# A change to a kernel

A Trainium2 kernel in Tile. Each change is traced through the code before it is run; then its result is given, and at the end why.

## The inputs

The reference program's inputs, by name, type and shape:

~~~text
x: float32 [6250, 48]
src: int32 [200000]
dst: int32 [200000]
edge_attr_16: float32 [200000, 16]
edge_attr_40: float32 [200000, 40]
edge_weight: float32 [200000]
node_type_119: int32 [6250]
node_vec: float32 [6250]
L0_gnn_Wq: float32 [4, 48, 48]
L0_gnn_gq: float32 [4, 48]
L0_gnn_bq: float32 [4, 48]
L0_gnn_Wk: float32 [4, 48, 48]
L0_gnn_gk: float32 [4, 48]
L0_gnn_bk: float32 [4, 48]
L0_gnn_Wm: float32 [4, 48, 48]
L0_gnn_Wu: float32 [4, 96, 48]
L0_gnn_go: float32 [4, 48]
L0_gnn_bo: float32 [4, 48]
L0_gnn_F1W: float32 [40, 48]
L0_gnn_F1b: float32 [48]
L0_gnn_F2W: float32 [48, 48]
L0_gnn_F2b: float32 [48]
L0_gnn_gn: float32 [48]
L0_gnn_bn: float32 [48]
L0_gnn_emb: float32 [119, 32]
L0_gnn_adapt: float32 [32, 32]
L1_gnn_W1: float32 [112, 128]
L1_gnn_b1: float32 [128]
L1_gnn_W2: float32 [128, 128]
L1_gnn_b2: float32 [128]
L1_gnn_W3: float32 [128, 48]
L1_gnn_b3: float32 [48]
~~~

## The kernel

This version passes the check below. Parts that the changes do not touch are left out, as marked.

~~~python
import math
from contextlib import ExitStack
import concourse.bass as bass
import concourse.tile as tile
from concourse import mybir
from concourse._compat import with_exitstack
from concourse.masks import make_identity
F32 = mybir.dt.float32
BF = mybir.dt.bfloat16
I32 = mybir.dt.int32
I16 = mybir.dt.int16
AF = mybir.ActivationFunctionType
OP = mybir.AluOpType
AX = mybir.AxisListType
PSUM = bass.MemoryType.PSUM
DRAM = bass.MemoryType.DRAM
P = 128
N, E, H = 6250, 200000, 48
NB = 49
NP = NB * P
J = 1564
EP = J * P
C = 40
CHUNKS = [(i * C, C) for i in range(38)] + [(1520, 24), (1544, 12), (1556, 8)]
CS = 16
GN = 10
RBF, EF, G, L, NEL = 40, 16, 32, 4, 119
HID = 128
CUT = 6.0
BIG = 1e30
ROUND = 12582912.0
def pj(t):
    return t.rearrange("(p j) w -> p j w", j=J)
def bp(t):
    return t.rearrange("(b p) w -> p b w", p=P)
@with_exitstack
def gnn_kernel(ctx: ExitStack, tc: tile.TileContext, A, out: bass.AP):
    nc = tc.nc
    V, S, T = nc.vector, nc.scalar, nc.tensor
    const = ctx.enter_context(tc.tile_pool(name="const", bufs=1))
    dram = ctx.enter_context(tc.tile_pool(name="dram", bufs=1, space=DRAM))
    edges_in = ExitStack()
    ends_pool = edges_in.enter_context(tc.tile_pool(name="ends", bufs=1))
    ends = {}
    for k, name in (("s", "src"), ("d", "dst")):
        ends[k] = ends_pool.tile([P, J], I32, name=f"ends_{k}")
        (nc.sync if k == "s" else nc.scalar).dma_start(ends[k], A[name].rearrange("(p j) -> p j", j=J))
    ew = ends_pool.tile([P, J], F32, name="ew")
    nc.sync.dma_start(ew, A["edge_weight"].rearrange("(p j) -> p j", j=J))
    Z = 23 * H
    zeros = ends_pool.tile([P, Z], F32, name="zeros")
    V.memset(zeros, 0.0)
    ident = const.tile([P, P], F32, name="ident")
# ... lines 54 to 62 stand in the diff
    ones_pp = const.tile([P, P], F32, name="ones_pp")
    V.memset(ones_pp, 1.0)
    node_i = const.tile([P, NB], I32, name="node_i")
    nc.gpsimd.iota(node_i, pattern=[[P, NB]], base=0, channel_multiplier=1)
    node_f = const.tile([P, NB], F32, name="node_f")
    V.tensor_copy(node_f, node_i)
    def row_of(name, src, w):
        t = const.tile([P, w], F32, name=name)
        nc.sync.dma_start(t, bass.AP(tensor=src.tensor, offset=src.offset, ap=[[0, P], [1, w]]))
        return t
    def copy_of(name, src):
        t = const.tile(list(src.shape), F32, name=name)
        nc.sync.dma_start(t, src)
        return t
    def column_of(name, src, w):
        t = const.tile([w, 1], F32, name=name)
        nc.sync.dma_start(t, src.rearrange("(w o) -> w o", o=1))
        return t
    x = const.tile([P, NB, H], F32, name="x")
    nc.sync.dma_start(x, bp(A["x"]))
# ... lines 83 to 89 stand in the diff
        return bass.AP(tensor=src.tensor, offset=src.offset, ap=[[0, P], [H, L], [1, H]])
    for i, n in enumerate("kq"):
        nc.sync.dma_start(wkq[:, :, i, :], A[f"L0_gnn_W{n}"].rearrange("l w o -> w l o"))
        for m, v in enumerate("gb"):
            nc.sync.dma_start(rows_kq[:, :, m, i, :], as_rows(A[f"L0_gnn_{v}{n}"]))
    for m, v in enumerate("gb"):
# ... lines 96 to 104 stand in the diff
    V.memset(f1w, 0.0)
    f1b = const.tile([2 * H, 1], F32, name="f1b")
    f2 = const.tile([2 * H + 3, 2, H], F32, name="f2")
    V.memset(f2, 0.0)
    for t in range(2):
        nc.sync.dma_start(f1w[t * RA:t * RA + RBF, t * H:(t + 1) * H], A["L0_gnn_F1W"])
        nc.sync.dma_start(f1w[t * RA + RBF:(t + 1) * RA, 2 * H + t:2 * H + t + 1], ones_pp[0:1, 0:1])
        nc.sync.dma_start(f1b[t * H:(t + 1) * H, :], A["L0_gnn_F1b"].rearrange("(w o) -> w o", o=1))
        nc.sync.dma_start(f2[t * H:(t + 1) * H, t, :], A["L0_gnn_F2W"])
        nc.sync.dma_start(f2[2 * H + t:2 * H + t + 1, t, :], ones_pp[0:1, 0:H])
        nc.sync.dma_start(f2[2 * H + 2:2 * H + 3, t, :], A["L0_gnn_F2b"].rearrange("(o w) -> o w", o=1))
    w1, w2, w3 = (copy_of(f"w{i}", A[f"L1_gnn_W{i}"]) for i in (1, 2, 3))
    b1, b2 = (column_of(f"b{i}", A[f"L1_gnn_b{i}"], HID) for i in (1, 2))
    W0 = H + G + 1
    WS, WD = 3 + RBF + W0, 3 + EF
    rows_a = dram.tile([EP, RA], F32, name="rows_a")
    seed = dram.tile([EP + NP, W0], F32, name="seed")
    JC = 40
    steps = dram.tile([P, JC], F32, name="steps")
    dst_steps = dram.tile([P * JC, JC], F32, name="dst_steps")
    rows = {k: dram.tile([EP, w], F32, name=f"rows_{k}") for k, w in (("s", WS), ("d", WD))}
    keyrow = dram.tile([J, P], I16, name="keyrow")
    lorow = dram.tile([J, P], BF, name="lorow")
    spread = {k: dram.tile([EP + NP, H], F32, name=f"spread_{k}") for k in "sd"}
    state0 = dram.tile([EP + 1, H + 1], F32, name="state0")
    state_a = dram.tile([EP + 1, H + 2], F32, name="state_a")
    state_h = dram.tile([EP + 1, H], F32, name="state_h")
    far0 = dram.tile([NP + P, H + 1], F32, name="far0")
    far_a = dram.tile([NP + P, H + 2], F32, name="far_a")
    far_h = dram.tile([NP + P, H], F32, name="far_h")
    tab0 = dram.tile([NP, W0], F32, name="tab0")
    tab_kv = dram.tile([NP, 2 * H + 1], F32, name="tab_kv")
    tab_q = dram.tile([NP, H], F32, name="tab_q")
# ... lines 138 to 146 left out
    em = ends_pool.tile([P, NB, H], F32, name="em")
    V.memset(em, 0.0)
    def cleared(table, queue, n=17):
        w = table.shape[1]
        i = Z // w
        while EP // P % i:
            i -= 1
        q = EP // P // i // n
        v = table[0:EP, :].rearrange("(c q p i) w -> p c q (i w)", c=n, q=q, i=i)
        for c in range(n):
            tc.keep_in_program_order(queue.dma_start(v[:, c], zeros[:, None, :i * w].to_broadcast([P, q, i * w])))
            yield
    lowest = ends_pool.tile([P, NB], F32, name="lowest")
    V.memset(lowest, -BIG)
    def no_far_sums():
        for far, st, w in ((far0, state0, H + 1), (far_a, state_a, H + 1), (far_h, state_h, H)):
            tc.keep_in_program_order(nc.sync.dma_start(far[0:NP, 0:w].rearrange("(p b) w -> p b w", b=NB),
                                                       zeros[:, None, :w].to_broadcast([P, NB, w])))
            nc.sync.dma_start(st[EP:EP + 1, 0:w], zeros[0:1, :w])
            yield
        nc.sync.dma_start(far_a[0:NP, H + 1:].rearrange("(p b) w -> p b w", b=NB), lowest[:, :, None])
        nc.sync.dma_start(state_a[EP:EP + 1, H + 1:], lowest[0:1, 0:1])
        yield
    def by_columns(pool, wid, w, name, cols=C, **kw):
        return pool.tile([P, cols, w], F32, name=name, **kw)[:, :wid, :]
    def by_features(pool, w, wid, name, cols=C, **kw):
        t = pool.tile([P, w, cols], F32, name=name, **kw)
        return t.rearrange("p f c -> p (f c)")[:, :w * wid].rearrange("p (f c) -> p f c", c=wid)
    def blocks(n=4, start=0, end=NB):
        for b0 in range(start, end, n):
            yield b0, min(n, end - b0)
    def turned(pool, psum, v, b0, nb, w, name, bufs, ps_bufs):
        ps = psum.tile([P, 4, P], F32, name="turn_ps", bufs=ps_bufs)
        for i in range(nb):
            tc.keep_in_program_order(T.transpose(ps[:w, i, :], v[:, b0 + i, :], ident))
        t = pool.tile([w, 4, P], F32, name=name, bufs=bufs)
        S.copy(t[:, :nb, :], ps[:w, :nb, :])
        return t
    def spread_rows(k, src, b0=0, nb=NB):
        for b in range(b0, b0 + nb):
            scatter(spread[k][:], start_at[k][:, b:b + 1], src[:, b - b0, :], f"spread_{k}")
    FG = 12
    def in_psum(psum, src, name):
        t = psum.tile([P, C], F32, name=name)[:, :src.shape[1]]
        S.copy(t, src)
        return t
    def factors(pool, name, fg=FG, cols=C):
# ... lines 194 to 196 left out
        def put(c, v):
# ... lines 198 to 202 left out
            S.copy(u[:, :, 1:], v[:, None, 1:].to_broadcast([P, fg, wid - 1]))
            return t
        return put
    def runs(psum, dst, fac, first, before_, w, put, fg=FG, cols=C):
        wid = dst.shape[2]
        flat = dst.rearrange("p f c -> p (f c)")
        for f0 in range(0, w, fg):
# ... lines 210 to 212 left out
            if before_ is not None:
                V.scalar_tensor_tensor(v[:, :n, 0], before_[:, f0:f0 + n], first, v[:, :n, 0],
                                       op0=OP.mult, op1=OP.add)
            V.tensor_tensor_scan(flat[:, f0 * wid:(f0 + n) * wid], fac[:, :n * wid],
                                 v.rearrange("p f c -> p (f c)")[:, :n * wid], 0.0, OP.mult, OP.add)
# ... lines 218 to 225 left out
    def copied(src):
        return lambda v, f0, n: S.copy(v, by_feature(src[:, :, f0:f0 + n]))
    cnt, start_at, end_at = {}, {}, {}
    for k in "sd":
        for d, name, dt in ((cnt, "cnt", F32), (start_at, "start_at", I32), (end_at, "end_at", I32)):
            d[k] = const.tile([P, NB], dt, name=f"{name}_{k}")
    AHEAD = 4
    NS = 4
    def one_hots(pool, rows_, lo, hi, j0, n, full):
        ol = pool.tile([P, full, P], BF, name="ol", bufs=2)[:, :n, :]
        V.tensor_tensor(ol, lo[:, j0:j0 + n, None].to_broadcast([P, n, P]),
                        rows_[:, None, :].to_broadcast([P, n, P]), op=OP.is_equal)
        oh = pool.tile([P, full, NB], BF, name="oh", bufs=2)[:, :n, :]
        V.tensor_tensor(oh, hi[:, j0:j0 + n, None].to_broadcast([P, n, NB]),
                        rows_[:, None, :NB].to_broadcast([P, n, NB]), op=OP.is_equal)
        return ol, oh
    def counted(pool, hist, rows_, lo, hi, ns, B):
        for j0 in range(0, J, B):
            n = min(B, J - j0)
            ol, oh = one_hots(pool, rows_, lo, hi, j0, n, B)
            for b in range(n):
                T.matmul(hist[:, b % ns, :NB], ol[:, b, :], oh[:, b, :],
                         start=(j0 + b < ns), stop=(j0 + b >= J - ns))
            yield
    def places(k, pool, psum, hist, ns, bases):
        of = pool.tile([P, ns, NB], F32, name="of")
# ... lines 252 to 257 left out
        T.matmul(earlier[:, :NB], before, n, start=True, stop=True)
# ... lines 259 to 261 left out
        T.matmul(total[:, :NB], ones_pp, n, start=True, stop=True)
# ... lines 263 to 265 left out
        V.tensor_tensor_scan(st, ones_pp[:, :NB], tot[:, :NB], 0.0, OP.mult, OP.add)
# ... lines 267 to 272 left out
    def run_ends(k, pool, st):
        f = pool.tile([P, 5, NB], F32, name="f")
        en, has, t, u, c = (f[:, i, :] for i in range(5))
        V.scalar_tensor_tensor(en, cnt[k], -1.0, st, op0=OP.add, op1=OP.add)
        V.tensor_scalar(has, cnt[k], 0.0, None, op0=OP.is_gt)
# ... lines 278 to 281 left out
        V.tensor_scalar(u, node_f, float(EP), None, op0=OP.add)
        choose(c, st, u, has)
        V.tensor_copy(start_at[k], c)
        V.memset(u, float(EP))
        choose(c, en, u, has)
        V.tensor_copy(end_at[k], c)
    def ranked(k, pool, big, psum, consts, lo, hi, key, keyrow, lorow, bases, pos):
        B = 8
        hs_ps = psum.tile([P, NS, NB], F32, name="hs_ps", bufs=1)
        T.matmul(hs_ps, ident, bases, start=True, stop=True)
        for j0 in range(0, J, B):
# ... lines 293 to 303 left out
            for b0 in range(0, n, NS):
                hs = big.tile([P, NS, NB], F32, name="hs")
                tc.keep_in_program_order(S.copy(hs, hs_ps[:, :, :NB]))
                for b in range(NS):
                    T.matmul(g[:, b0 + b, :], olt[:, b0 + b, :], hs[:, b, :], start=True, stop=True)
                for b in range(NS):
                    T.matmul(hs_ps[:, b, :NB], ol[:, b0 + b, :], oh[:, b0 + b, :], start=False, stop=True,
                             skip_group_check=True)
            up = big.tile([P, B], F32, name="up")[:, :n]
            same = big.tile([P, P], F32, name="same")
            for b in range(n):
                V.scalar_tensor_tensor(same, krow[:, b, :], key[:, j0 + b:j0 + b + 1], consts[:, 1],
                                       op0=OP.is_equal, op1=OP.mult, accum_out=up[:, b:b + 1])
            pick = big.tile([P, B, NB], F32, name="pick")[:, :n, :]
            V.tensor_mul(pick, oh, g)
            at = big.tile([P, B], F32, name="at")[:, :n]
            V.tensor_reduce(at, pick, AX.X, OP.add)
            V.tensor_add(pos[:, j0:j0 + n], at, up)
            yield
    def digits(pool, key, scratch):
        t = scratch.tile([P, J], I32, name="scratch")
        both = []
        for name, op, v in (("lo", OP.bitwise_and, P - 1), ("hi", OP.arith_shift_right, 7)):
# ... lines 327 to 329 left out
            both.append(d)
        return both
    def payload(pool, k, j0, attr, ends, ew):
        wid = min(CS, J - j0)
        s = slice(j0, j0 + wid)
        a = by_columns(pool, wid, attr.shape[1], f"a_{k}", CS)
        tc.keep_in_program_order(nc.sync.dma_start(a, pj(attr)[:, s, :]))
        r = by_columns(pool, wid, rows[k].shape[1], f"r_{k}", CS, bufs=3)
        tc.keep_in_program_order(S.copy(r[:, :, 3:3 + attr.shape[1]], a))
        S.copy(r[:, :, 0], ends[k][:, s])
        S.copy(r[:, :, 1], ends["d" if k == "s" else "s"][:, s])
        S.copy(r[:, :, 2], ew[:, s])
        return r
    def sort(k, attr, ends, ew, early=None, behind=None, more=None, beside=None):
        with tc.tile_pool(name=f"sort_{k}", bufs=1) as sp:
# ... lines 345 to 347 left out
            with tc.tile_pool(name=f"sort_hist_{k}", bufs=1) as hp, \
                    tc.tile_pool(name=f"sort_ps_{k}", bufs=1, space=PSUM) as psum:
                def as_rows():
                    for v, rows_ in ((key, keyrow), (lof, lorow)):
                        for j0 in range(0, J, P):
                            n = min(P, J - j0)
                            ps = psum.tile([P, P], F32, name="row_ps", bufs=1)
                            T.transpose(ps[:n, :], v[:, j0:j0 + n], ident)
                            t = hp.tile([P, P], rows_.dtype, name=f"row_{rows_.dtype}", bufs=4)
                            S.copy(t[:n, :], ps[:n, :])
# ... lines 358 to 361 left out
                V.tensor_copy(row_ps, row_i)
                lof = hp.tile([P, J], F32, name="lof")
                turn, first = as_rows(), early(sp, hp, psum) if early else iter(())
                for i, _ in enumerate(counted(hp, hist, row_ps, lo, hi, NS, 16)):
# ... lines 366 to 370 left out
                    next(first, None)
                for _ in (*turn, *first):
# ... lines 373 to 376 left out
            pos = sp.tile([P, J], I32, name="scratch")
            with tc.tile_pool(name=f"sort_io_{k}", bufs=2) as io, \
                    tc.tile_pool(name=f"rank_ps_{k}", bufs=1, space=PSUM) as psum, \
                    tc.tile_pool(name=f"rank_ps2_{k}", bufs=2, space=PSUM) as psum2:
                consts = psum.tile([P, 2, P], F32, name="consts")
                V.tensor_copy(consts[:, 0], row_i)
                V.tensor_scalar(consts[:, 1], rel_i, 0.0, None, op0=OP.is_lt)
# ... lines 384 to 390 left out
                for _ in range(AHEAD):
# ... lines 392 to 402 left out
                for _ in beside_:
                    pass
    fall_i = ends_pool.tile([P, 1], I32, name="fall_i")
    nsd = ends_pool.tile([P, J], F32, name="nsd")
    logm = const.tile([P, NB], F32, name="logm")
    t0 = ends_pool.tile([P, NB, W0], F32, name="t0")
    def shift(pool, by):
        t = pool.tile([P, P], F32, name=f"shift{by}", bufs=1)
        V.tensor_scalar(t, rel_i, float(-by), None, op0=OP.is_equal)
        return t
    def dst_order(pool, psum):
# ... lines 414 to 417 left out
        V.tensor_scalar(edge[:, 0:1], node_f[:, 0:1], float(P - 1), float(NP), op0=OP.is_equal, op1=OP.mult)
        V.tensor_scalar(edge[:, 1:2], node_f[:, 0:1], 0.0, -1.0, op0=OP.is_equal, op1=OP.mult)
        ps = psum.tile([P, P], F32, name="small_ps", bufs=1)
        T.matmul(ps[:, 0:1], shift(pool, 1), ends_of[:, 0:1], start=True, stop=True)
        T.matmul(ps[:, 1:2], shift(pool, -1), ends_of[:, 1:2], start=True, stop=True)
# ... lines 423 to 427 left out
        V.tensor_reduce(fall, nsd, AX.X, OP.max)
        ps = psum.tile([P, P], F32, name="small_ps", bufs=1)
        T.matmul(ps[:, 0:1], ones_pp, fall, start=True, stop=True)
# ... lines 431 to 434 left out
        V.tensor_scalar(nsd, nsd, fall, None, op0=OP.mult)
    def dst_runs(pool, psum):
# ... lines 437 to 443 left out
        ps = psum.tile([P, P], F32, name="small_ps", bufs=1)
        T.transpose(ps, df[:, 0:1].to_broadcast([P, P]), ident)
# ... lines 446 to 448 left out
        for b0 in range(0, NB, 7):
            t = pool.tile([P, 7, P], BF, name="less")
            V.tensor_tensor(t, firsts[:, None, :].to_broadcast([P, 7, P]),
                            node_f[:, b0:b0 + 7, None].to_broadcast([P, 7, P]), op=OP.is_lt)
            V.tensor_reduce(n[:, 0, b0:b0 + 7], t, AX.X, OP.add)
        at = pool.tile([P, NB], I32, name="at")
        got = pool.tile([P, NB, JC], F32, name="got")
        def below(i, table):
            V.tensor_scalar(n[:, i - 1], n[:, i - 1], -1.0, 0.0, op0=OP.add, op1=OP.max)
            if i == 2:
                V.scalar_tensor_tensor(n[:, 1], n[:, 0], float(JC), n[:, 1], op0=OP.mult, op1=OP.add)
            V.tensor_copy(at, n[:, i - 1])
            for b in range(NB):
                gather(got[:, b, :], table[:], at[:, b:b + 1])
            yield
            tc.keep_in_program_order(
                V.tensor_tensor(got, got, node_f[:, :, None].to_broadcast([P, NB, JC]), op=OP.is_lt))
            V.tensor_reduce(n[:, i], got, AX.X, OP.add)
# ... lines 467 to 469 left out
        V.memset(st[:, NB:], float(EP))
        V.scalar_tensor_tensor(st[:, :NB], n[:, 1], float(JC), n[:, 2], op0=OP.mult, op1=OP.add)
        V.scalar_tensor_tensor(st[:, :NB], n[:, 0], float(J - JC * JC), st[:, :NB], op0=OP.mult, op1=OP.add)
        ps = psum.tile([P, P], F32, name="small_ps", bufs=1)
        T.matmul(ps[:, :NB], shift(pool, 1), st[:, :NB], start=True, stop=False)
        T.matmul(ps[:, :NB], shift(pool, 1 - P), st[:, 1:], start=False, stop=True)
        V.tensor_sub(cnt["d"], ps[:, :NB], st[:, :NB])
        run_ends("d", pool, st[:, :NB])
    def node_table(pool, psum):
        V.tensor_mul(t0[:, :, 0:H], x, mult[:, :, None].to_broadcast([P, NB, H]))
        S.copy(t0[:, :, W0 - 1], mult)
        both = pool.tile([NEL, 2, G], F32, name="both")
        nc.sync.dma_start(both[:, 0], A["L0_gnn_emb"])
        ps = psum.tile([P, P], F32, name="small_ps", bufs=1)
        T.transpose(ps[:G, :NEL], both[:, 0], ident[:NEL, :NEL])
        turned_ = pool.tile([G, NEL], F32, name="emb_t")
        S.copy(turned_, ps[:G, :NEL])
        ps = psum.tile([P, P], F32, name="small_ps", bufs=1)
        T.matmul(ps[:NEL, :G], turned_, adapt, start=True, stop=True)
        S.copy(both[:, 1], ps[:NEL, :G])
        types = A["node_type_119"]
        for b0 in range(0, NB, 7):
            yield
            z = pool.tile([P, 7, P], I32, name="types", bufs=2)
            nc.sync.dma_start(z, bass.AP(tensor=types.tensor, offset=types.offset + b0 * P, ap=[[0, P], [1, 7 * P]]))
            is_type = pool.tile([P, 7, P], F32, name="is_type", bufs=2)
            V.tensor_scalar(is_type, z, node_f[:, 0:1], None, op0=OP.is_equal)
            ps = psum.tile([P, 7, 2, G], F32, name="emb_ps", bufs=1)
            for i in range(7):
                T.matmul(ps[:, i], is_type[:NEL, i, :], both, start=True, stop=True)
            S.copy(em[:, b0:b0 + 7, 0:G], ps[:, :, 0])
            S.copy(t0[:, b0:b0 + 7, H:H + G], ps[:, :, 1])
# ... lines 502 to 519 stand in the diff
        next(search)
        for _ in cleared(seed, nc.sync):
            pass
        yield
        dst_order(hp, psum)
        for _ in range(22):
            yield
        next(search)
        yield from node_table(hp, psum)
        for _ in range(18):
            yield
        next(search, None)
        for b in range(NB):
            scatter(seed[:], start_at["d"][:, b:b + 1], t0[:, b, :], "seed")
        weight_products(psum)
    def whole_seed():
        unsorted = nc.values_load(fall_i[0:1, 0:1], min_val=0, max_val=P)
        with tc.If(unsorted > 0), tc.tile_pool(name="whole_seed", bufs=2) as pool:
            for j0 in range(0, J, CS):
                t = by_columns(pool, min(CS, J - j0), W0, "t", CS)
                for j in range(t.shape[1]):
                    gather(t[:, j, :], tab0[:], ends["d"][:, j0 + j:j0 + j + 1])
                nc.sync.dma_start(pj(seed[0:EP, :])[:, j0:j0 + t.shape[1], :], t)
    SG = 27
    def expanded(pool, psum):
        fac = factors(pool, "fac", SG, CS)
        first = pool.tile([P, 1, W0], F32, name="first", bufs=1)
        gather(first[:, 0, :], tab0[:], ends["d"][:, 0:1])
        before = [first[:, 0, :]]
        def rest(j0, r):
            wid = r.shape[1]
            t = by_columns(pool, wid, W0, "seeds", CS)
            tc.keep_in_program_order(nc.sync.dma_start(t, pj(seed[0:EP, :])[:, j0:j0 + wid, :]))
            fac_, x0 = fac(j0 // CS, nsd[:, j0:j0 + wid]), 3 + RBF
            for f0 in range(0, W0, SG):
# ... lines 555 to 557 left out
                S.copy(r[:, :, x0 + f0:x0 + f0 + SG], by_column(f))
            before[0] = r[:, wid - 1, x0:]
        return rest
    def beside(pool):
        def clear():
            yield from cleared(spread["s"], nc.sync)
            yield from no_far_sums()
            yield from cleared(spread["d"], nc.sync)
        zero = clear()
        for i in range(-(-J // 8)):
            if 8 * i % CS == 0:
                r = payload(pool, "d", 8 * i, A["edge_attr_16"], ends, ew)
                nc.scalar.dma_start(pj(rows["d"][:])[:, 8 * i:8 * i + r.shape[1], :], r)
            if i % 5 == 4:
                next(zero, None)
            if i == 120:
                spread_rows("s", em)
            yield
    sort("s", A["edge_attr_40"], ends, ew, early, whole_seed, expanded, beside)
    unsorted = nc.values_load(fall_i[0:1, 0:1], min_val=0, max_val=P)
    with tc.If(unsorted > 0):
        sort("d", A["edge_attr_16"], ends, ew)
    edges_in.close()
    node = ctx.enter_context(tc.tile_pool(name="node", bufs=1))
    def numbers(name, g):
        return node.tile([P, 2 * GN], F32, name=name)[:, :g]
    def scratch(n):
        return node.tile([P, GN, H], F32, name="scratch", bufs=2)[:, :n, :]
    def layernorm(v, n):
        m = numbers("ln_m", n)
        V.tensor_reduce(m, v, AX.X, OP.add)
        V.tensor_scalar(m, m, 1.0 / H, None, op0=OP.mult)
        V.tensor_tensor(v, v, m[:, :, None].to_broadcast([P, n, H]), op=OP.subtract)
        sq = scratch(n)
        S.activation(sq, v, AF.Square)
        var = numbers("ln_var", n)
        V.tensor_reduce(var, sq, AX.X, OP.add)
        r = rsqrt_var(var, n)
        V.tensor_mul(v, v, r[:, :, None].to_broadcast([P, n, H]))
    def rsqrt_var(var, g):
        V.tensor_scalar(var, var, 1.0 / H, 1e-5, op0=OP.mult, op1=OP.add)
        return rsqrt(numbers("rs_r", g), numbers("rs_t", g), var)
    def rsqrt(r, t, var):
# ... lines 601 to 604 left out
        V.tensor_scalar(t, t, -0.5, 1.5, op0=OP.mult, op1=OP.add)
        V.tensor_mul(r, r, t)
        return r
    def affine(v, n, g, b):
        V.tensor_mul(v, v, g[:, None, :].to_broadcast([P, n, H]))
        V.tensor_add(v, v, b[:, None, :].to_broadcast([P, n, H]))
    def between(k, state, far_tab, w, *steps):
        own, far = (node.tile([P, NB * (H + 2)], F32, name=name)[:, :NB * w].rearrange("p (b w) -> p b w", w=w)
                    for name in ("own", "far"))
        for b in range(NB):
            if b == GN // 2:
# ... lines 616 to 620 left out
        groups = list(blocks(GN))
# ... lines 622 to 627 left out
    rd2 = const.tile([P, NB], F32, name="rd2")
    rd3 = const.tile([P, NB], F32, name="rd3")
    rcd = const.tile([P, NB], F32, name="rcd")
    def per_node(v, b0, n):
        return v[:, b0:b0 + n, None].to_broadcast([P, n, H])
    def degrees():
        d, t = (node.tile([P, NB], F32, name=f"deg{i}") for i in range(2))
        for rd, op in ((rd2, OP.max), (rd3, OP.add)):
# ... lines 636 to 640 left out
    ns = const.tile([P, J], F32, name="ns")
    other = const.tile([P, J], I32, name="other")
    seg0 = const.tile([P, 1], I32, name="seg0")
    far_at = const.tile([P, 1], I32, name="far_at")
    cont = const.tile([P, P], F32, name="cont")
    thru = const.tile([P, P], F32, name="thru")
    def segments_begin(k, pool):
        prev = pool.tile([P, 1], F32, name="seg_prev", bufs=1)
        V.memset(prev, -1.0)
        nc.sync.dma_start(prev[1:P, :], pj(rows[k][:])[0:P - 1, J - 1, 0:1])
        f = pool.tile([P, 1], F32, name="seg_first", bufs=1)
        nc.sync.dma_start(f, pj(rows[k][:])[:, 0, 0:1])
# ... lines 653 to 659 left out
    def segments_end(k, pool, psum, f, last):
        nxt = pool.tile([P, 1], F32, name="seg_next", bufs=1)
        V.memset(nxt, -1.0)
        nc.sync.dma_start(nxt[0:P - 1, :], pj(rows[k][:])[1:P, 0, 0:1])
        V.tensor_tensor(nxt, nxt, f, op=OP.not_equal)
        V.tensor_mul(nxt, nxt, ns[:, 0:1])
        none = pool.tile([P, 1], F32, name="seg_none", bufs=1)
        V.tensor_scalar(none, node_f[:, 0:1], float(NP), None, op0=OP.add)
# ... lines 668 to 673 left out
        V.tensor_tensor(t, f, last, op=OP.is_equal)
        V.tensor_mul(t, t, ns[:, 0:1])
        for dst, v in ((cont, ns[:, 0:1]), (thru, t)):
            ps = psum.tile([P, P], F32, name="cy_ps", bufs=1)
            T.transpose(ps, v.to_broadcast([P, P]), ident)
# ... lines 679 to 685 left out
    carried = const.tile([P, H + 2], F32, name="carried")
    def carries(pool, psum, last, w, softmax):
        ps = psum.tile([P, P], F32, name="cy_ps", bufs=1)
        T.transpose(ps[:w, :], last[:, :w], ident)
# ... lines 690 to 694 left out
        if softmax:
            ps_m = psum.tile([P, P], F32, name="cy_ps", bufs=1)
            T.transpose(ps_m, last[:, w:w + 1].to_broadcast([P, P]), ident)
# ... lines 698 to 700 left out
            V.tensor_scalar(pen, thru[:w, :], BIG, -BIG, op0=OP.mult, op1=OP.add)
            mrun = pool.tile([w, P + 1], F32, name="cy_mrun", bufs=1)
            V.memset(mrun[:, 0:1], -BIG)
            V.tensor_tensor_scan(mrun[:, 1:], pen, mt, -BIG, OP.add, OP.max)
# ... lines 705 to 712 left out
            V.tensor_tensor_scan(run[:, 1:], a, vt, 0.0, OP.mult, OP.add)
            m = pool.tile([w, P], F32, name="cy_mi", bufs=1)
            V.tensor_scalar(pen, cont[:w, :], BIG, -BIG, op0=OP.mult, op1=OP.add)
# ... lines 716 to 718 left out
            T.transpose(ps_b[:, :w], m, ident[:w, :w])
            V.tensor_copy(cin[:, w:w + 1], ps_b[:, 0:1])
        else:
            V.tensor_tensor_scan(run[:, 1:], thru[:w, :], vt, 0.0, OP.mult, OP.add)
        V.tensor_mul(vt, run[:, :P], cont[:w, :])
        ps_v = psum.tile([P, P], F32, name="cy_ps", bufs=1)
        T.transpose(ps_v[:, :w], vt, ident[:w, :w])
        V.tensor_copy(cin[:, :w], ps_v[:, :w])
    def first_rows(pool, table, name):
        t = pool.tile([P, H], F32, name=name, bufs=1)
        gather(t, table[:], seg0[:, 0:1])
        return t
    h = const.tile([P, NB, H], F32, name="h")
    V.tensor_scalar(logm, mult, 1.0, None, op0=OP.max)
    S.activation(logm, logm, AF.Ln)
    def gated_sums(ep, psum):
# ... lines 735 to 739 left out
        before = {"q": first_rows(ep, tab_q, "first"), "s": None, "prev": prev}
        X0 = 3 + RBF
        def begun(c):
            c0, wid = CHUNKS[c]
            s = slice(c0, c0 + wid)
            r = by_columns(ep, wid, WS, "r")
            nc.sync.dma_start(r, pj(rows["s"][:])[:, s, :])
            q = by_columns(ep, wid, H, "q")
            nc.sync.dma_start(q, pj(spread["s"][0:EP, :])[:, s, :])
            before["prev"] = segments_chunk(c0, wid, r, before["prev"])
            ra = by_columns(ep, wid, RA, "ra")
            S.copy(ra[:, :, 0:RBF], r[:, :, 3:X0])
            fac, first = factor(c, ns[:, s]), ns[:, c0:c0 + 1]
            kept[c] = r, ra, fac, first
            yield
            u = ep.tile([P, C], F32, name="u")[:, :wid]
            V.tensor_scalar(u, r[:, :, 2], 1.0 / (2.0 * CUT), None, op0=OP.mult)
            n = ep.tile([P, C], F32, name="n", bufs=1)[:, :wid]
            V.tensor_scalar(n, u, ROUND, None, op0=OP.add)
            V.tensor_scalar(n, n, -ROUND, None, op0=OP.add)
# ... lines 760 to 762 left out
            V.tensor_scalar(u, u, -1.0, 1.0, op0=OP.mult, op1=OP.add)
            V.scalar_tensor_tensor(u, r[:, :, 2], CUT, u, op0=OP.is_lt, op1=OP.mult)
            nc.gpsimd.tensor_tensor(r[:, :, X0:X0 + H], r[:, :, X0:X0 + H], u[:, :, None].to_broadcast([P, wid, H]),
                                    op=OP.mult)
            yield
            qf = by_features(ep, G, wid, "qf", bufs=1)
            runs(psum, qf, fac, first, before["q"], G, copied(q))
# ... lines 770 to 773 left out
            V.tensor_reduce(ra[:, :, RBF], q[:, :, :G], AX.X, OP.add)
            nc.scalar.dma_start(pj(rows_a[:])[:, s, :], ra)
        kept = {}
        for _ in begun(0):
            pass
        for c, (c0, wid) in enumerate(CHUNKS):
            s = slice(c0, c0 + wid)
            r, ra, fac, first = kept.pop(c)
# ... lines 782 to 784 left out
            S.copy(v[:, H, :], r[:, :, WS - 1])
            def pairs(i):
                return 4 * i, min(4, wid // 2 - 4 * i)
            def turn(i, _):
                k0, n = pairs(i)
                ps = psum.tile([2 * RA, 4, P], F32, name="ps_t")[:, :n]
                for k in range(n):
                    T.transpose(ps[:, k, :], two[:, k0 + k, :], ident)
                at = ep.tile([2 * RA, 4, P], F32, name="at")[:, :n]
                S.copy(at, ps)
                next(ahead, None)
                return at
            def hidden(i, at):
                n = pairs(i)[1]
                ps = psum.tile([2 * H + 2, 4, P], F32, name="ps_1")[:, :n]
                T.matmul(ps, f1w, at, start=True, stop=True)
# ... lines 801 to 804 left out
            def outer(i, hi):
                k0, n = pairs(i)
                ps = psum.tile([P, 4, 2, H], F32, name="ps_2")[:, :n]
                for k in range(n):
                    T.matmul(ps[:, k], hi[:, k, :], f2, start=True, stop=True)
# ... lines 810 to 812 left out
            for _ in ahead:
                pass
            if before["s"] is not None:
                V.scalar_tensor_tensor(v[:, :, 0], before["s"], first, v[:, :, 0], op0=OP.mult, op1=OP.add)
            sf = by_features(ep, H + 1, wid, "sf", bufs=1)
            flat, values = (t.rearrange("p f c -> p (f c)") for t in (sf, v))
            for f0 in range(0, H + 1, FG):
                j = slice(f0 * wid, min(f0 + FG, H + 1) * wid)
                V.tensor_tensor_scan(flat[:, j], fac[:, :j.stop - j.start], values[:, j], 0.0, OP.mult, OP.add)
            before["s"] = kept_last(ep, sf, "last_s")
            st = by_columns(ep, wid, H + 1, "st", bufs=1)
            S.copy(st, by_column(sf))
            nc.scalar.dma_start(pj(state0[0:EP, :])[:, s, :], st)
        return f, before["prev"], before["s"]
    with tc.tile_pool(name="e0", bufs=2) as ep:
        with tc.tile_pool(name="e0_ps", bufs=2, space=PSUM) as psum:
            f, last, sums = gated_sums(ep, psum)
        with tc.tile_pool(name="e0_ps2", bufs=1, space=PSUM) as psum:
            segments_end("s", ep, psum, f, last)
            carries(ep, psum, sums, H + 1, 0)
    def first_h(own, far, b0, n, _):
        v = h[:, b0:b0 + n, :]
        V.tensor_add(own, own, far)
        tot = numbers("tot", n)
        V.tensor_scalar(tot, own[:, :, H], 1e-8, None, op0=OP.max)
        V.reciprocal(tot, tot)
        V.tensor_mul(v, own[:, :, 0:H], tot[:, :, None].to_broadcast([P, n, H]))
        V.tensor_add(v, v, x[:, b0:b0 + n, :])
        layernorm(v, n)
        affine(v, n, gn, bn)
    def weighed(own, far, b0, n, _):
        top, e = numbers("top", n), node.tile([P, 2, GN], F32, name="e")[:, :, :n]
        V.tensor_max(top, own[:, :, H + 1], far[:, :, H + 1])
        d = node.tile([P, 2, GN], F32, name="d")[:, :, :n]
        for i, v in enumerate((own, far)):
            V.tensor_sub(e[:, i], v[:, :, H + 1], top)
        S.activation(e, e, AF.Exp)
        for i, v in enumerate((own, far)):
            V.tensor_mul(d[:, i], v[:, :, H], e[:, i])
        V.scalar_tensor_tensor(d[:, 0], d[:, 0], 1e-10, d[:, 1], op0=OP.add, op1=OP.add)
        V.reciprocal(d[:, 0], d[:, 0])
        V.tensor_mul(e, e, d[:, 0:1].to_broadcast([P, 2, n]))
# ... lines 855 to 884 stand in the diff
                    T.matmul(ps[i // KB][:, i % KB], ht[:, i - q0, :], wkq[:, l], start=True, stop=True)
            return ps
        return step
    def keys(l):
        def step(own, far, b0, n, ps):
# ... lines 890 to 901 stand in the diff
            V.tensor_add(q, kq[:, :, 1], rows_kq[:, l, 1, 1:2].to_broadcast([P, n, H]))
            S.copy(kv[:, :, H], logm[:, b0:b0 + n])
# ... lines 904 to 910 stand in the diff
        V.tensor_add(v, v, h[:, b0:b0 + n, :])
        layernorm(v, n)
        nc.sync.dma_start(bp(tab_x[:])[:, b0:b0 + n, :], v)
        spread_rows("d", v, b0, n)
    with tc.tile_pool(name="n1_ps", bufs=1, space=PSUM) as psum:
        between("s", state0, far0, H + 1, first_h, products(0, psum), keys(0))
    KC = 10
    def attention(l):
        with tc.tile_pool(name=f"e{l}", bufs=2) as ep, \
                tc.tile_pool(name=f"e{l}_ps", bufs=1, space=PSUM) as psum, \
                tc.tile_pool(name=f"e{l}_ps2", bufs=2, space=PSUM) as psum2:
# ... lines 922 to 938 stand in the diff
                for j0 in range(0, wid, KC):
                    j1 = min(j0 + KC, wid)
                    ka = psum2.tile([P, KC, H], F32, name="ka")[:, :j1 - j0, :]
                    T.matmul(ka, ident, t[:, j0:j1, 0:H], start=True, stop=False)
                    T.matmul(ka[:, :, 0:RBF], tenth, r[:, j0:j1, 0:RBF], start=False, stop=True)
                    V.tensor_mul(q[:, j0:j1, :], by_column(qf)[:, j0:j1, :], ka)
                sc = ep.tile([P, C], F32, name="sc")[:, :wid]
                V.tensor_reduce(sc, q, AX.X, OP.add)
                V.tensor_add(sc, sc, t[:, :, H])
                now, ago = m[:, c0 + 1:c0 + wid + 1], m[:, c0:c0 + wid]
                pen = ep.tile([P, C], F32, name="pen")[:, :wid]
                V.tensor_scalar(pen, ns[:, s], BIG, -BIG, op0=OP.mult, op1=OP.add)
                V.tensor_tensor_scan(now, pen, sc, m[:, c0:c0 + 1], OP.add, OP.max)
                V.tensor_sub(sc, sc, now)
                es = psum2.tile([P, C], F32, name="es")[:, :wid]
                S.activation(es, sc, AF.Exp)
                a = ep.tile([P, C], F32, name="a")[:, :wid]
                V.tensor_sub(a, ago, now)
                V.tensor_mul(a, a, ns[:, s])
                S.activation(a, a, AF.Exp)
                V.tensor_mul(a, a, ns[:, s])
                def weighted_values(v, f0, n, t=t, es=es):
                    if f0 == H:
                        S.copy(v, es[:, None, :])
                    else:
                        V.tensor_mul(v, by_feature(t[:, :, H + 1 + f0:H + 1 + f0 + n]),
                                     es[:, None, :].to_broadcast([P, n, wid]))
                sf = by_features(ep, H + 1, wid, "sf", bufs=1)
                runs(psum2, sf, decay(c, a), a[:, 0:1], before_s, H + 1, weighted_values)
                before_s = kept_last(ep, sf, "last_s")
                st = by_columns(ep, wid, H + 2, "st", bufs=1)
                S.copy(st[:, :, 0:H + 1], by_column(sf))
                S.copy(st[:, :, H + 1], now)
                nc.scalar.dma_start(pj(state_a[0:EP, :])[:, s, :], st)
            last = ep.tile([P, H + 2], F32, name="last", bufs=1)
            S.copy(last[:, 0:H + 1], before_s)
            S.copy(last[:, H + 1:], m[:, J:J + 1])
            carries(ep, psum, last, H + 1, 1)
        with tc.tile_pool(name=f"u{l}_ps", bufs=1, space=PSUM) as psum:
            more = (products(l + 1, psum), keys(l + 1)) if l + 1 < L else (first_x,)
# ... lines 979 to 984 stand in the diff
        prev, f = segments_begin("d", ep)
        factor = factors(ep, "fac")
        before_q = first_rows(ep, tab_x, "first")
        before_s = None
        for c, (c0, wid) in enumerate(CHUNKS):
            s = slice(c0, c0 + wid)
            r = by_columns(ep, wid, WD, "r")
            nc.sync.dma_start(r, pj(rows["d"][:])[:, s, :])
            q = by_columns(ep, wid, H, "q")
            nc.sync.dma_start(q, pj(spread["d"][0:EP, :])[:, s, :])
            prev = segments_chunk(c0, wid, r, prev)
            S.copy(dw[:, s], r[:, :, 2])
            t = by_columns(ep, wid, W, "t")
            for j in range(wid):
                gather(t[:, j, 0:H], tab_x[:], other[:, c0 + j:c0 + j + 1])
            fac, first = factor(c, ns[:, s]), ns[:, c0:c0 + 1]
            qf = by_features(ep, H, wid, "qf", bufs=1)
            runs(psum2, qf, fac, first, before_q, H, copied(q))
            before_q = kept_last(ep, qf, "last_q")
            S.copy(t[:, :, H:2 * H], by_column(qf))
            S.copy(t[:, :, 2 * H:], r[:, :, 3:])
            msg = by_columns(ep, wid, H, "msg", bufs=1)
            def turn(i, _):
                ps = psum.tile([W, 4, P], F32, name="ps_t")
                for k in range(4):
                    T.transpose(ps[:, k, :], t[:, 4 * i + k, :], ident)
                at = ep.tile([W, 4, P], F32, name="at")
                S.copy(at, ps)
                return at
            def first_layer(i, at):
                ps = psum.tile([HID, 4, P], F32, name="ps_1")
                T.matmul(ps, w1, at, start=True, stop=True)
                h1 = ep.tile([HID, 4, P], F32, name="h1")
                S.activation(h1, ps, AF.Relu, bias=b1)
                return h1
            def second_layer(i, h1):
                ps = psum.tile([HID, 4, P], F32, name="ps_1")
                T.matmul(ps, w2, h1, start=True, stop=True)
                h2 = ep.tile([HID, 4, P], F32, name="h2")
                V.tensor_scalar(h2, ps, b2, 0.0, op0=OP.add, op1=OP.max)
                return h2
            def third_layer(i, h2):
                ps = psum1.tile([P, 4, H], F32, name="ps_3")
                for k in range(4):
                    T.matmul(ps[:, k, :], h2[:, k, :], w3, start=True, stop=True)
# ... lines 1030 to 1032 left out
            runs(psum2, sf, fac, first, before_s, H, copied(msg))
            before_s = kept_last(ep, sf, "last_s")
            st = by_columns(ep, wid, H, "st", bufs=1)
            S.copy(st, by_column(sf))
            nc.scalar.dma_start(pj(state_h[0:EP, :])[:, s, :], st)
        lastf = ep.tile([P, 1], F32, name="lastf", bufs=1)
        V.tensor_copy(lastf, prev)
        return f, lastf, before_s
    with tc.tile_pool(name="e9", bufs=2) as ep:
        with tc.tile_pool(name="e9_ps", bufs=2, space=PSUM) as psum, \
                tc.tile_pool(name="e9_ps1", bufs=1, space=PSUM) as psum1, \
                tc.tile_pool(name="e9_ps2", bufs=2, space=PSUM) as psum2:
            f, lastf, sums = edge_mlp(ep, psum, psum1, psum2)
        with tc.tile_pool(name="e9_ps3", bufs=1, space=PSUM) as psum:
            segments_end("d", ep, psum, f, lastf)
            carries(ep, psum, sums, H, 0)
    def behind_mlp(own, far, b0, n, _):
# ... lines 1050 to 1052 left out
        V.tensor_mul(t, per_node(cnt["d"], b0, n), b3[:, None, :].to_broadcast([P, n, H]))
# ... lines 1054 to 1058 left out
    def behind_second(own, far, b0, n, _):
# ... lines 1060 to 1064 left out
    def scaled(rd):
        def step(own, far, b0, n, _):
# ... lines 1067 to 1069 left out
    def behind_third(own, far, b0, n, _):
# ... lines 1071 to 1083 left out
    def weighted(n, weights):
        with tc.tile_pool(name=f"g{n}", bufs=2) as ep, \
                tc.tile_pool(name=f"g{n}_ps", bufs=1, space=PSUM) as psum, \
                tc.tile_pool(name=f"g{n}_ps2", bufs=2, space=PSUM) as psum2:
            factor = factors(ep, "fac")
            before_s = None
            for c, (c0, wid) in enumerate(CHUNKS):
                s = slice(c0, c0 + wid)
                t = by_columns(ep, wid, H, "t", bufs=3)
# ... lines 1093 to 1095 left out
                if weights is not None:
                    w_ps = in_psum(psum2, weights[:, s], "w_ps")
                    def put(v, f0, n, t=t, w_ps=w_ps):
                        V.tensor_mul(v, by_feature(t[:, :, f0:f0 + n]), w_ps[:, None, :].to_broadcast([P, n, wid]))
                sf = by_features(ep, H, wid, "sf", bufs=1)
                runs(psum2, sf, factor(c, ns[:, s]), ns[:, c0:c0 + 1], before_s, H, put)
                before_s = kept_last(ep, sf, "last_s")
                st = by_columns(ep, wid, H, "st")
                S.copy(st, by_column(sf))
                nc.scalar.dma_start(pj(state_h[0:EP, :])[:, s, :], st)
            carries(ep, psum, before_s, H, 0)
# ... lines 1107 to 1114 left out
def kernel(**inputs):
# ... lines 1116 to 1123 left out
    for name in _INS:
        a = _np.ascontiguousarray(inputs[name])
        if name in ("src", "dst"):
            a = padded(a, EP, N)
        elif name.startswith("edge_"):
            a = padded(a, EP, 0)
# ... lines 1130 to 1133 left out
        elif name == "node_vec":
            a = _np.ascontiguousarray(padded(a, NP, 0).reshape(NB, P).T)
# ... lines 1136 to 1142 left out
~~~

## The check

Each version is built for the chip and then run in the instruction-level simulator with its race detector on. The run must end, and the outputs must be finite and agree with the reference within bounds. A version can fail by a data race, a semaphore race, a deadlock, NaN or inf, wrong values, a read of memory that it has not written, or a refusal by the build. The simulator fills memory that was never written with NaN and refuses most reads of bytes that still belong to an earlier tile. Tile gives a tile its slot at its first write; tiles of one tag take their slots in the order in which the code first writes them, while other ready work may be reordered; a deadlock over slots is found when the kernel is built.

## Change 1, to the kernel above

~~~diff
--- before.py
+++ after.py
@@ -54,9 +54,9 @@
     make_identity(nc, ident)
     tenth = const.tile([P, P], F32, name="tenth")
     V.tensor_scalar(tenth, ident, 0.1, None, op0=OP.mult)
-    row_i = const.tile([P, P], I32, name="row_i")
+    row_i = ends_pool.tile([P, P], I32, name="row_i")
     nc.gpsimd.iota(row_i, pattern=[[1, P]], base=0, channel_multiplier=0)
-    rel_i = const.tile([P, P], I32, name="rel_i")
+    rel_i = ends_pool.tile([P, P], I32, name="rel_i")
     nc.gpsimd.iota(rel_i, pattern=[[1, P]], base=0, channel_multiplier=-1)
     before = const.tile([P, P], F32, name="before")
     V.tensor_scalar(before, rel_i, 0.0, None, op0=OP.is_gt)
@@ -83,7 +83,7 @@
     mult = const.tile([P, NB], F32, name="mult")
     nc.sync.dma_start(mult, A["node_vec"])
     adapt = copy_of("adapt", A["L0_gnn_adapt"])
-    wkq = const.tile([H, L, 2, H], F32, name="wkq")
+    wkq = const.tile([H, L, 3, H], F32, name="wkq")
     rows_kq = const.tile([P, L, 2, 2, H], F32, name="rows_kq")
     rows_o = const.tile([P, L, 2, H], F32, name="rows_o")
     def as_rows(src):
@@ -96,9 +96,10 @@
         nc.sync.dma_start(rows_o[:, :, m, :], as_rows(A[f"L0_gnn_{v}o"]))
     wm = const.tile([H, L, H], F32, name="wm")
     nc.sync.dma_start(wm, A["L0_gnn_Wm"].rearrange("l w o -> w l o"))
-    wu = const.tile([H, L, 2, H], F32, name="wu")
+    wu = const.tile([H, L, H], F32, name="wu")
     for t in range(2):
-        nc.sync.dma_start(wu[:, :, t, :], A["L0_gnn_Wu"][:, t * H:(t + 1) * H, :].rearrange("l w o -> w l o"))
+        nc.sync.dma_start(wu if t else wkq[:, :, 2, :],
+                          A["L0_gnn_Wu"][:, t * H:(t + 1) * H, :].rearrange("l w o -> w l o"))
     gn, bn, b3 = (row_of(n[-2:], A[n], H) for n in ("L0_gnn_gn", "L0_gnn_bn", "L1_gnn_b3"))
     RA = RBF + 1
     f1w = const.tile([2 * RA, 2 * H + 2], F32, name="f1w")
@@ -502,18 +503,17 @@
         nc.scalar.dma_start(bp(tab0[:]), t0)
         nc.scalar.dma_start(bp(tab_q[:]), em)
     def weight_products(psum):
-        mean = const.tile([H, L * 2], F32, name="mean")
-        V.tensor_reduce(mean, wkq.rearrange("w l i o -> w (l i) o"), AX.X, OP.add)
+        mean, kq = const.tile([H, L, 2], F32, name="mean"), wkq[:, :, 0:2, :]
+        V.tensor_reduce(mean, kq, AX.X, OP.add)
         V.tensor_scalar(mean, mean, 1.0 / H, None, op0=OP.mult)
-        V.tensor_sub(wkq.rearrange("w l i o -> w (l i) o"), wkq.rearrange("w l i o -> w (l i) o"),
-                     mean[:, :, None].to_broadcast([H, L * 2, H]))
+        V.tensor_sub(kq, kq, mean[:, :, :, None].to_broadcast([H, L, 2, H]))
         for l in range(L):
             ps = psum.tile([P, P], F32, name="small_ps", bufs=1)
             T.transpose(ps[:H, :H], wm[:, l, :], ident[:H, :H])
             V.tensor_copy(wm[:, l, :], ps[:H, :H])
             ps = psum.tile([P, P], F32, name="small_ps", bufs=1)
-            T.matmul(ps[:H, :H], wm[:, l, :], wu[:, l, 1, :], start=True, stop=True)
-            V.tensor_copy(wu[:, l, 1, :], ps[:H, :H])
+            T.matmul(ps[:H, :H], wm[:, l, :], wu[:, l, :], start=True, stop=True)
+            V.tensor_copy(wu[:, l, :], ps[:H, :H])
     def early(pool, hp, psum):
         yield
         search = dst_runs(hp, psum)
@@ -855,30 +855,31 @@
         for i, v in enumerate((own, far)):
             V.tensor_mul(v[:, :, 0:H], v[:, :, 0:H], e[:, i, :, None].to_broadcast([P, n, H]))
         V.tensor_add(own[:, :, 0:H], own[:, :, 0:H], far[:, :, 0:H])
+    layer0 = ExitStack()
+    zh = layer0.enter_context(tc.tile_pool(name="layer0", bufs=1)).tile([P, NB, H], F32, name="zh")
     def update(l, psum):
         def step(own, far, b0, n, _):
-            pz = psum.tile([P, GN, H], F32, name="z_ps", bufs=2)[:, :n, :]
+            pz = psum.tile([P, GN, H], F32, name="z_ps", bufs=1)[:, :n, :]
             for q0, nb in blocks(4, 0, n):
-                ht = turned(node, psum, h, b0 + q0, nb, H, "turned", 4, 3)
                 at = turned(node, psum, own[:, :, 0:H], q0, nb, H, "turned", 4, 3)
                 for i in range(nb):
-                    T.matmul(pz[:, q0 + i, :], ht[:, i, :], wu[:, l, 0, :], start=True, stop=False)
-                    T.matmul(pz[:, q0 + i, :], at[:, i, :], wu[:, l, 1, :], start=False, stop=True)
+                    T.matmul(pz[:, q0 + i, :], at[:, i, :], wu[:, l, :], start=True, stop=True)
             return pz
         return step
     def next_h(l):
         def step(own, far, b0, n, pz):
             z, v = scratch(n), h[:, b0:b0 + n, :]
-            S.copy(z, pz)
-            V.scalar_tensor_tensor(z, pz, 0.01, z, op0=OP.mult, op1=OP.max)
+            V.tensor_add(z, pz, zh[:, b0:b0 + n, :])
+            V.scalar_tensor_tensor(z, z, 0.01, z, op0=OP.mult, op1=OP.max)
             V.tensor_add(v, v, z)
             layernorm(v, n)
             affine(v, n, rows_o[:, l, 0, :], rows_o[:, l, 1, :])
         return step
-    KB = 5
+    KB = 3
+    late = []
     def products(l, psum):
         def step(own, far, b0, n, _):
-            ps = [psum.tile([P, KB, 2, H], F32, name="kq_ps", bufs=2)[:, :nb] for _, nb in blocks(KB, 0, n)]
+            ps = [psum.tile([P, KB, 3, H], F32, name="kq_ps", bufs=4)[:, :nb] for _, nb in blocks(KB, 0, n)]
             for q0, nb in blocks(4, 0, n):
                 ht = turned(node, psum, h, b0 + q0, nb, H, "turned", 4, 3)
                 for i in range(q0, q0 + nb):
@@ -890,12 +891,13 @@
             kq = node.tile([P, GN, 2, H], F32, name="kq", bufs=2)[:, :n]
             parts = [(kq[:, q0:q0 + nb], ps[q0 // KB], q0, nb) for q0, nb in blocks(KB, 0, n)]
             for t, p, q0, nb in parts:
-                S.activation(t, p, AF.Square)
+                S.activation(t, p[:, :, 0:2], AF.Square)
+                S.copy(zh[:, b0 + q0:b0 + q0 + nb, :], p[:, :, 2])
             var = numbers("kq_var", 2 * n)
             V.tensor_reduce(var, kq.rearrange("p b t w -> p (b t) w"), AX.X, OP.add)
             r = rsqrt_var(var, 2 * n).rearrange("p (b t) -> p b t", t=2)
             for t, p, q0, nb in parts:
-                V.tensor_mul(t, p, r[:, q0:q0 + nb, :, None].to_broadcast([P, nb, 2, H]))
+                V.tensor_mul(t, p[:, :, 0:2], r[:, q0:q0 + nb, :, None].to_broadcast([P, nb, 2, H]))
             V.tensor_mul(kq, kq, rows_kq[:, l, 0:1].to_broadcast([P, n, 2, H]))
             kv, q = node.tile([P, GN, 2 * H + 1], F32, name="kv")[:, :n], own[:, :, 0:H]
             V.tensor_add(kv[:, :, 0:H], kq[:, :, 0], rows_kq[:, l, 1, 0:1].to_broadcast([P, n, H]))
@@ -904,7 +906,10 @@
             S.copy(kv[:, :, H + 1:], h[:, b0:b0 + n, :])
             nc.sync.dma_start(bp(tab_kv[:])[:, b0:b0 + n, :], kv)
             nc.sync.dma_start(bp(tab_q[:])[:, b0:b0 + n, :], q)
-            spread_rows("s", q, b0, n)
+            if b0 + n < NB:
+                spread_rows("s", q, b0, n)
+            else:
+                late.append(lambda: spread_rows("s", q, b0, n))
         return step
     def first_x(own, far, b0, n, _):
         v = x[:, b0:b0 + n, :]
@@ -922,17 +927,19 @@
             m = ep.tile([P, J + 1], F32, name="m", bufs=1)
             V.memset(m[:, 0:1], -BIG)
             factor, decay = factors(ep, "fac"), factors(ep, "dec")
-            before_q = first_rows(ep, tab_q, "first")
-            before_s = None
+            before_q = before_s = None
             for c, (c0, wid) in enumerate(CHUNKS):
                 s = slice(c0, c0 + wid)
                 r = by_columns(ep, wid, RA, "r")
                 nc.sync.dma_start(r, pj(rows_a[:])[:, s, :])
-                q = by_columns(ep, wid, H, "q")
-                nc.sync.dma_start(q, pj(spread["s"][0:EP, :])[:, s, :])
                 t = by_columns(ep, wid, 2 * H + 1, "t")
                 for j in range(wid):
                     gather(t[:, j, :], tab_kv[:], other[:, c0 + j:c0 + j + 1])
+                if c == 0:
+                    late.pop()()
+                    before_q = first_rows(ep, tab_q, "first")
+                q = by_columns(ep, wid, H, "q")
+                nc.sync.dma_start(q, pj(spread["s"][0:EP, :])[:, s, :])
                 qf = by_features(ep, H, wid, "qf", bufs=1)
                 runs(psum2, qf, factor(c, ns[:, s]), ns[:, c0:c0 + 1], before_q, H, copied(q))
                 before_q = kept_last(ep, qf, "last_q")
@@ -979,6 +986,7 @@
             between("s", state_a, far_a, H + 2, weighed, update(l, psum), next_h(l), *more)
     for l in range(L):
         attention(l)
+    layer0.close()
     dw = const.tile([P, J], F32, name="dw")
     def edge_mlp(ep, psum, psum1, psum2):
         W = 2 * H + EF
~~~

### Trace

1. The hunks, in order.
   - `row_i`, `rel_i`: from `const` to `ends_pool`, 512 B per partition each.
   - `wkq`: `[H, L, 2, H]` to `[H, L, 3, H]`. `wu`: `[H, L, 2, H]` to `[H, L, H]`. The first half of `Wu` is loaded into `wkq[:, :, 2, :]`.
   - `weight_products`: `mean` is `[H, L, 2]`, `kq` is a view of two thirds of `wkq`, and `wu` is indexed without its third axis.
   - New pool `layer0` with `zh` `[P, NB, H]`. `update`: `z_ps` `bufs=1`, no transpose of `h`, one matmul per block. `next_h` adds `zh`.
   - `products`: `KB` 3, `kq_ps` `[P, 3, 3, H]`, `bufs=4`. `keys` reads `p[:, :, 0:2]` and copies slice 2 to `zh`.
   - The last group's `spread_rows` goes into `late`. `attention` runs it after chunk 0's gathers, then reads `tab_q` and `spread["s"]`.
   - `layer0.close()` after the four layers.

2. Does anything read `row_i` or `rel_i` after `edges_in.close()`? Printed readers are `before` (at setup), `row_ps`, `consts` and `shift`. All `shift` calls printed are in `dst_order` and `dst_runs`, inside the first sort, and the second sort also precedes the close. `ends_pool` is opened above both tiles. Some lines of `segments_*` and `carries` are left out and are not judged.

3. Weights. For t=0 the target is `wkq[:, :, 2, :]`, `[48, 4, 48]`; for t=1 it is `wu`, `[48, 4, 48]`. The source `Wu[:, t*H:(t+1)*H, :]` rearranged to `w l o` has the same shape. The earlier loop fills i = 0 and 1, so all three slices of `wkq` are written.

4. Does mean subtraction now touch slice 2? `kq = wkq[:, :, 0:2, :]` excludes it. The reduction is `[48, 4, 2, 48]` to `[48, 4, 2]`, matching the new `mean`. `tensor_sub` has three free dims in each operand: steps (144, 48, 1) for `kq` and (2, 1, 0) for the mean. The kernel has `tensor_mul` on `[P, nb, 2, H]` with a broadcast innermost dim, the same rank. Then `wm @ wu[:, l, :]` is 48x48 into `small_ps` and is copied back over `wu[:, l, :]`. This is the old slice 1 under a new index.

5. Is `zh` the right product? Formerly z = h·wu0 + agg·(Wm·wu1), accumulated in PSUM. Now `products(l)` computes `ht @ wkq[:, l]`, whose columns 96..143 are h·wu0 of layer l, and `keys(l)` copies them to `zh`. The `h` used is what `first_h` or `next_h(l-1)` left for that group. No printed line writes `h` again before `next_h(l)`, which reads `zh` and only then does `V.tensor_add(v, v, z)`. So `h` is the one that `update(l)` used to transpose.

6. Is `zh` written before read, and not overwritten early? The n1 pass runs `keys(0)` over blocks 0-9, 10-19, 20-29, 30-39, 40-48, covering all 49. `next_h(0)` reads them in the u0 pass. In that pass `keys(1)` for a group consumes products of the `h` that `next_h(0)` wrote, so its write follows the read by data as well as by tile tracking. For l=3 `first_x` stands instead and writes no `zh`; `next_h(3)` reads what `keys(3)` wrote in u2.

7. PSUM space and bank limits. `kq_ps`: 3·3·48·4 = 1728 B, one bank; four buffers take 4 banks. `turn_ps`: 4·128·4 = 2048 B, one bank, 3 buffers. `z_ps`: 10·48·4 = 1920 B, one bank. The u pass holds 1+3+4 = 8 banks, exactly the eight the Trainium skill gives per partition on its PSUM page. The `e{l}_ps` pools are closed by their `with` before `u{l}_ps` opens. n1 takes 7. A matmul output is 144 fp32, within one bank.

8. PSUM bits. Each z matmul now has `start=True, stop=True`, and blocks of one bank follow each other. A later start clears bits, not data, per the PSUM page, and nothing accumulates afterwards, so finished columns stay. The same holds for `kq_ps`.

9. Slots. `blocks(3, 0, 10)` gives 3, 3, 3, 1: four tiles per group in four slots. Before, 5 and 5 filled two of two. So one group in flight fills the tag in both versions. Could `z_ps` with one slot deadlock? The loop in `between` is left out. If `update` of group g+1 is written before `next_h` of group g, its first matmul waits for the slot. `next_h(g)` needs `pz(g)`, `zh` and vector scratch, none of which comes from the later matmuls, so it can run and free the slot. The transposes held in program order belong to `update` (3 `turned` tiles of 4) and `products`; `next_h` waits on none of a later group. No cycle appears.

10. Operand legality. `V.tensor_add(z, pz, zh...)` has one PSUM and one SBUF input, legal by the limit of one PSUM tensor input. `scalar_tensor_tensor(z, z, 0.01, z, mult, max)` is in place with equal patterns and gives max(0.01z, z). `S.copy` and `S.activation` read PSUM into SBUF in fp32. `V.tensor_mul(t, p[:, :, 0:2], r)` has shape `[P, nb, 2, H]` throughout.

11. `late`. Groups end at 10, 20, 30, 40, 49; only 40+9 = 49 fails `b0 + n < NB`, so one lambda per `between` with `keys`. Appends: n1, u0, u1, u2. Pops: attention 0, 1, 2, 3. Balanced, never an empty pop. `q`, `b0`, `n` are locals of that call of `step`, so the closure keeps 40, 9 and that `own` view.

12. Is `own` still alive at the pop? It is a `node` tile and `node` stays open. The next `own` is first written in the next `between`, after the deferred scatters in program order, so its slot waits for them. Chunk 0 reads `spread["s"]` only after `late.pop()()`, and later chunks follow. `tab_q` is stored whole in `keys`, so `first_rows` moving down loses nothing. `before_q` is set at c=0 before `runs` uses it.

13. SBUF. `const` loses 1024 B and `ends_pool` gains 1024 B; `wkq` +768 and `wu` −768 cancel. `zh` adds 49·48·4 = 9408 B during attention, a net +8384 B there. A rough sum of the tiles: `const` about 54,600 with `dw`, `node` about 44,300, `layer0` 9,408, `e{l}` about 103,000, total about 211,300 against about 212,800. Tiles of `factors` and `carries` are partly left out, so the last few KiB cannot be fixed. The total is tight but below, and remains the main doubt.

14. Pool order: `layer0` opens after `e0` closes and closes before `e9` opens, inside `node`. Nothing printed reads `zh` later.

15. Weighing. No fault in values, ordering or slots is found. The riskiest new access is the deferred read of `own`; it is closed by the pop standing before chunk 0's `spread["s"]` load and before the next `own`. The remaining risk is a refusal for SBUF space in attention, then a slot cycle over `z_ps`. The forecast is a pass.

Verdict before the run: it passes the check (chance of passing: 80 in 100).

### Result

The version passed the check. It also gave the right result on a Trainium2 chip.

## Why change 1 passed

A near version deadlocked:

~~~text
DeadlockException: Deadlock detected!
Tile pen_48869 (needed by I-48870, InstTensorScalarPtr from kernel.py::957) is waiting for a slot of tag 'pen' (without tag= or offset=, a tile's tag is its name) of pool 'e0' (bufs=2); all of that tag's slots are held by pen_48468, pen_48666.
Tile r_48705 (needed by I-48706, InstDMACopy from kernel.py::934) is waiting for a slot of tag 'r' (without tag= or offset=, a tile's tag is its name) of pool 'e0' (bufs=2); all of that tag's slots are held by r_48273, r_48502.
[cut]
~~~

From that version to this one:

~~~diff
--- before.py
+++ after.py
@@ -860,5 +860,5 @@
     def update(l, psum):
         def step(own, far, b0, n, _):
-            pz = psum.tile([P, GN, H], F32, name="z_ps", bufs=2)[:, :n, :]
+            pz = psum.tile([P, GN, H], F32, name="z_ps", bufs=1)[:, :n, :]
             for q0, nb in blocks(4, 0, n):
                 at = turned(node, psum, own[:, :, 0:H], q0, nb, H, "turned", 4, 3)
@@ -880,5 +880,5 @@
     def products(l, psum):
         def step(own, far, b0, n, _):
-            ps = [psum.tile([P, KB, 3, H], F32, name="kq_ps", bufs=2)[:, :nb] for _, nb in blocks(KB, 0, n)]
+            ps = [psum.tile([P, KB, 3, H], F32, name="kq_ps", bufs=4)[:, :nb] for _, nb in blocks(KB, 0, n)]
             for q0, nb in blocks(4, 0, n):
                 ht = turned(node, psum, h, b0 + q0, nb, H, "turned", 4, 3)
~~~

The easiest break is the slot count of tag `kq_ps`. With `KB = 3`, a full group of 10 makes four tiles (3, 3, 3, 1), and a last group of 9 makes three.

All of a group's tiles must be live at once. `S.activation(t, p[:, :, 0:2], AF.Square)` reads every part, the reduction over all of `kq` gives `r`, and only then does `V.tensor_mul(t, p[:, :, 0:2], ...)` last read the first part.

With `bufs=2` the third tile's matmul waits for a slot that the first tile frees only after that matmul. With `bufs=4` all four fit.

Banks then decide `z_ps`: 3 for `turn_ps`, 4 and 2 would make 9; `bufs=1` makes 8, the PSUM page's limit. The kernel before the change had `KB = 5`: two tiles in two slots.

The near version's message shows `pen` and `r` of pool 'e0', which are likely victims downstream: `pen` needs only `ns` and fills its two slots while the gathers from `tab_kv` wait on the stuck node pass. The `kq_ps` entry is likely in the cut part. The rule, that a slot frees after its tile's last access, is Tile's; the message shows only that held slots keep a later tile waiting.

The trace in hindsight. Step 9 decided it: it counted "3, 3, 3, 1: four tiles per group in four slots", which is the right count. It then tested only `z_ps` for a cycle and did not say that all four must be live until `r` exists, so the real risk is closed by number, without its reason. Step 7's 1+3+4 = 8 banks recounts correctly.

Step 9's answer on `z_ps` rested on the left-out loop of `between`, and step 13's total of about 211,300 on left-out tiles. The pass settles both doubts for the build: no slot cycle and no lack of SBUF space. The chip run also gave the right values.

To carry over. When a change makes a group of PSUM tiles smaller and so more numerous, count the tiles that must stay live until a reduction over the whole group is done. Compare that count with the tag's `bufs`, then add up the banks of all tags open together.
